# A change to a kernel

A Trainium2 kernel in raw Bass. Each change is traced through the code before it is run; then its result is given, and at the end why.

## The inputs

From the reference program:

~~~python
kernel_name = 'mk_flamingo_gated_d4_seqx_r8_b01a31'
~~~

The reference program's inputs, by name, type and shape:

~~~text
x: float32 [2, 512, 128]
ctx_768: float32 [2, 154, 96]
mask_1x1xSxS2_bk0: bool [1, 1, 512, 154]
g_xattn: float32 [4]
g_ffn: float32 [4]
L0_xattn_Wq: float32 [128, 1024]
L0_xattn_Wk: float32 [96, 1024]
L0_xattn_Wv: float32 [96, 1024]
L0_xattn_Wo: float32 [1024, 128]
L0_xattn_bo: float32 [128]
L0_ffn_weight: float32 [128, 128]
L0_ffn_bias: float32 [128]
L1_xattn_ln_gamma: float32 [128]
L1_xattn_ln_beta: float32 [128]
L1_xattn_Wq: float32 [128, 1024]
L1_xattn_Wkv: float32 [96, 2048]
L1_xattn_Wo: float32 [1024, 128]
L1_xattn_bo: float32 [128]
L1_ffn_sim_matrix: float32 [128, 16]
L1_ffn_gates: float32 [16]
L1_ffn_q_proj: float32 [16, 128, 64]
L1_ffn_k_proj: float32 [16, 128, 64]
L1_ffn_v_proj: float32 [16, 128, 64]
L1_ffn_o_proj: float32 [16, 64, 128]
L2_xattn_Wq: float32 [128, 128]
L2_xattn_Wk: float32 [128, 96]
L2_xattn_Wv: float32 [128, 96]
L2_xattn_Wo: float32 [128, 128]
L2_xattn_bo: float32 [128]
L2_ffn_shared_up: float32 [2, 64, 128]
L2_ffn_shared_down: float32 [2, 128, 64]
L2_ffn_routed_up: float32 [16, 64, 128]
L2_ffn_routed_down: float32 [16, 128, 64]
L2_ffn_router_w: float32 [16, 128]
L3_xattn_w_q: float32 [128, 128]
L3_xattn_b_q: float32 [128]
L3_xattn_w_k: float32 [96, 128]
L3_xattn_b_k: float32 [128]
L3_xattn_w_v: float32 [96, 128]
L3_xattn_b_v: float32 [128]
L3_xattn_w_o: float32 [128, 128]
L3_xattn_b_o: float32 [128]
L3_ffn_W_r: float32 [128, 128]
L3_ffn_W_k: float32 [128, 128]
L3_ffn_W_v: float32 [128, 128]
L3_ffn_mu_r: float32 [128]
L3_ffn_mu_k: float32 [128]
~~~

## The kernel

This version passes the check below. Parts that the changes do not touch are left out, as marked.

~~~python
import numpy as np
import concourse.bass as bass
from concourse import mybir
from concourse.alu_op_type import AluOpType as ALU
F32 = mybir.dt.float32
BF16 = mybir.dt.bfloat16
F16 = mybir.dt.float16
FP8 = mybir.dt.float8e4
U8 = mybir.dt.uint8
ACT = mybir.ActivationFunctionType
AX = mybir.AxisListType
P = 128
B, SEQ, C = 2, 512, 128
TILES = B * SEQ // P
TPB = SEQ // P
KEYS, KPAD = 154, 160
# ... lines 17 to 21 left out
MASKED_ROW = 1e29
# ... lines 23 to 26 left out
SCALE = [1.0 / float(np.sqrt(np.float32(d))) for d in DIM]
# ... lines 28 to 31 left out
    at = 0
# ... lines 33 to 36 left out
W128_GROUPS = [
# ... lines 38 to 40 left out
    [("wq2", 128), ("wo2", 128), ("wq3", 128), ("wo3", 128), ("bq3", 1), ("bk3", 1), ("muR", 1), ("muK", 1),
     ("router", 16), ("up", 1152), ("down", 1152), ("wr", 128), ("wk", 128), ("wv", 128)],
# ... lines 43 to 47 left out
GROUP_SHIFT = [0, 0, W128["wqT0"][0] - GROUP_AT[2], W128["wqT0"][0] + GROUP_AT[3] - GROUP_AT[2] - GROUP_AT[3]]
# ... lines 49 to 53 left out
def build(nc, x, w128, w96, rows, mask, cf32, cbf, out):
    def sb(name, shape, dt=F32):
        return nc.alloc_sbuf_tensor(name, shape, dt)
# ... lines 57 to 71 left out
    G = [sb(f"G{s}", [P, B, 16, KEYS]) for s in range(2)]
# ... lines 73 to 76 left out
    KT = sb("KT", [P, 2, B, KPAD])
# ... lines 78 to 104 left out
    YT = sb("YT", [P, B, 1 + SEQ])
# ... lines 106 to 125 left out
    bank = [psum[:, i, :] for i in range(8)]
    def w(name, n=None, off=0):
        at, size = W128[name]
        at += GROUP_SHIFT[max(i for i in range(4) if at >= GROUP_AT[i])]
        return w128_sb[:, at + off:at + off + (size if n is None else n)]
    def wc(name, n=None, off=0):
        at, size = W96[name]
        return w96_sb[0:CTX, at + off:at + off + (size if n is None else n)]
    at = W96["wk0"][0]
    ys, PC, PCT, ge = (w96_sb[:, at + i * 2 * SEQ:at + (i + 1) * 2 * SEQ].rearrange("p (s n) -> p s n", s=2) for i in range(4))
    def row(name):
        at, size = ROWS[name]
        return rows_sb[:, at:at + size]
    ident = cf_sb[:, 0:P]
    colmask = cf_sb[:, P:2 * P]
    remmask = cf_sb[:, 2 * P:2 * P + 32]
    rowmask = cf_sb[:, 2 * P + 32:2 * P + 40]
    hm2 = cf_sb[:, 2 * P + 40:2 * P + 44]
    identb = cb_sb[:, 0:P]
    causal = cb_sb[:, P:2 * P]
    sel2 = cb_sb[0:96, 2 * P:10 * P].rearrange("p (e m) -> p e m", e=8)
    selm = cb_sb[:, 10 * P:15 * P]
    in_x, in_rows, in_c, in_mask = (sem(n) for n in ("in_x", "in_rows", "in_c", "in_mask"))
    in_96 = [sem(f"in_96{i}") for i in range(5)]
    in_w = [sem(f"in_w{i}") for i in range(4)]
    in_wq0 = [sem(f"in_wq0_{i}") for i in range(3)]
    in_wo0 = [sem(f"in_wo0_{i}") for i in range(2)]
    out_done = sem("out_done")
    out_r = sem("out_r")
    in_r = [sem(f"in_r{i}") for i in range(6)]
    names = ("warm_ready", "setup_pool", "mask_ready", "tg_ready", "botg_ready", "w8_step", "w8_ready",
             "kv_psum", "k16_psum", "kt_sb", "vt_sb", "g_psum", "g_sb", "vo_psum", "vom_sb", "vor_sb", "wom_sb",
             "stats", "mvs", "ves", "rstds", "lnout", "fstats", "fmvs", "fves", "frstds", "flnout", "f0_upd", "f3_upd", "rwt_sb", "xt_psum", "xt_sb", "q_psum", "q_sb",
             "scores", "rawmax", "negmax", "exps", "recips", "probs", "pt_psum", "pt_sb", "pv", "xbias", "xupd",
             "f8", "f8b", "f8t_psum", "f8t_sb", "f0_psum", "f0_16", "f0_b",
# ... lines 161 to 167 stand in the diff
    def dve_ln_stats(dve, n, src):
        dve.bn_stats(st6[:, n % 2, :], src).then_inc(S["stats"], 1)
        dve.wait_ge(S["stats"], n + 1)
        dve.bn_aggr(mv[:, n % 2, :], st6[:, n % 2, :]).then_inc(S["mvs"], 1)
    def pool_ln(pool, n):
        pool.wait_ge(S["mvs"], n + 1)
        pool.tensor_scalar(ve[:, n % 2, :], mv[:, n % 2, 1:2], LN_EPS, 1.0, ALU.add, ALU.mult).then_inc(S["ves"], 1)
        pool.wait_ge(S["ves"], n + 1)
        pool.tensor_tensor(rstd[:, n % 2, :], ve[:, n % 2, :], half[:, :], ALU.pow).then_inc(S["rstds"], 1)
    def dve_ln_apply(dve, n, src, dst):
        dve.wait_ge(S["rstds"], n + 1)
        dve.tensor_scalar(dst, src, mv[:, n % 2, 0:1], rstd[:, n % 2, :], ALU.subtract, ALU.mult).then_inc(S["lnout"], 1)
    def dve_f_stats(dve, l, t):
        n = TILES * l + t
        if l == 0:
            dve.wait_ge(S["xupd"], 2 + t + 1)
        else:
            dve.wait_ge(S["xupd"], XUPD[l] + t + 3)
        dve.bn_stats(st6f[:, n % 2, :], X[:, t, :]).then_inc(S["fstats"], 1)
        dve.wait_ge(S["fstats"], n + 1)
        dve.bn_aggr(mvf[:, n % 2, :], st6f[:, n % 2, :]).then_inc(S["fmvs"], 1)
    def pool_f_ln(pool, l, t):
        n = TILES * l + t
        pool.wait_ge(S["fmvs"], n + 1)
        pool.tensor_scalar(vef[:, n % 2, :], mvf[:, n % 2, 1:2], LN_EPS, 1.0, ALU.add, ALU.mult).then_inc(S["fves"], 1)
        pool.wait_ge(S["fves"], n + 1)
        pool.tensor_tensor(rstdf[:, n % 2, :], vef[:, n % 2, :], half[:, :], ALU.pow).then_inc(S["frstds"], 1)
    def dve_f_apply(dve, l, t):
        n = TILES * l + t
        k = TILES * (l - 1) + t
# ... lines 198 to 202 left out
        dve.tensor_scalar(xf[:, n % 2, :], X[:, t, :], mvf[:, n % 2, 0:1], rstdf[:, n % 2, :], ALU.subtract, ALU.mult).then_inc(S["flnout"], 1)
# ... lines 204 to 220 left out
    def pe_pre16(pe):
        def kv(n):
            l, blk = divmod(n, HEAD2)
# ... lines 224 to 229 left out
            pe.matmul(kbank(n)[:, 0:B * KEYS], wc(f"wk{l}", 128, 128 * blk), ctx, start=True, stop=True).then_inc(S["k16_psum"], 1)
# ... lines 231 to 241 left out
        def g(n):
            l, blk = divmod(n, HEAD2)
            if n in (0, 1, 4):
                pe.wait_ge(in_wq0[(0, 1, 4).index(n)], 16)
            elif n == HEAD2:
                pe.wait_ge(in_w[1], 16)
# ... lines 248 to 300 left out
    def act_pre16(act):
        def kt(n):
# ... lines 303 to 305 left out
            act.activation(keys(n), kbank(n)[:, 0:B * KEYS].rearrange("p (b k) -> p b k", b=B), ACT.Copy,
                           scale=SCALE[n // HEAD2]).then_inc(S["kt_sb"], 1)
        def g(n):
            l, blk = divmod(n, HEAD2)
# ... lines 310 to 317 left out
        for p in range(PAIRS):
# ... lines 319 to 329 left out
            if p == 1:
                act.wait_ge(in_rows, 16)
                act.activation(tg[:, :], row("g"), ACT.Tanh).then_inc(S["tg_ready"], 1)
                act.activation(sg[:, :], row("gates"), ACT.Exp, scale=-1.0).then_inc(S["sg_e"], 1)
# ... lines 334 to 336 left out
    def dve_setup(dve, part):
# ... lines 338 to 340 left out
        if part == 0:
            dve.wait_ge(in_mask, 16)
            dve.tensor_scalar(maskb[:, :, :], mask_u8[:, :, :], -LOWEST, LOWEST, ALU.mult, ALU.add).then_inc(S["mask_ready"], 1)
        if part == 1:
# ... lines 345 to 349 left out
            dve.tensor_scalar(wt[2][:, 0:NE], sg[:, :], 1.0, None, ALU.add).then_inc(S["sg_1"], 1)
            dve.wait_ge(S["sg_1"], 1)
            dve.reciprocal(sg[:, :], wt[2][:, 0:NE]).then_inc(S["sg_ready"], 1)
        if part == 2:
            dve.wait_ge(in_w[0], 16)
# ... lines 355 to 362 left out
        if part == 4:
            step(8, dve.scalar_tensor_tensor(wt[0][:, :], wf[1][:, :], 2.0, wt[1][:, :], ALU.mult, ALU.mult))
            step(9, dve.tensor_scalar(wt[1][:, :], wt[1][:, :], -1.0, 1.0, ALU.mult, ALU.add))
            step(10, dve.tensor_tensor(wt[1][:, :], wf[0][:, :], wt[1][:, :], ALU.mult))
            dve.tensor_tensor(w8T[:, :], wt[0][:, :], wt[1][:, :], ALU.add).then_inc(S["w8_ready"], 1)
# ... lines 368 to 399 left out
    def pe_pre1_kv(pe, l):
# ... lines 401 to 409 left out
        pe.matmul(kbank[:, 0:B * KPAD], wc(f"wk{l}"), wc("ctx"), start=True, stop=True)
# ... lines 411 to 420 left out
    def pe_pre1_unit(pe, l, k):
        n = KV0[l]
        b, g = divmod(k, UNITS[l])
# ... lines 424 to 434 left out
    def act_pre1_kv(act, l):
        n = KV0[l]
        act.wait_ge(S["kv_psum"], n + 1)
        bias = w("bk3") if l == 3 else 0.0
        act.activation(KT[:, n % 2, :, :], bank[KV_BANK[l]][:, 0:B * KPAD].rearrange("p (b k) -> p b k", b=B), ACT.Identity,
                       bias=bias).then_inc(S["kt_sb"], 1)
    def act_pre1_unit(act, l, k):
        b, g = divmod(k, UNITS[l])
        act.wait_ge(S["vo_psum"], 16 + KM0[l] + k + 1)
        act.activation(VOM[l % 2][:, b, 4 * g:4 * g + 4, :], bank[UNIT_BANK[k]][:, :].rearrange("p (h c) -> p h c", h=4), ACT.Copy).then_inc(S["vom_sb"], 1)
    def pool_pre1_wo(pool):
        pool.wait_ge(in_w[3], 16)
        pool.tensor_tensor(WOM[:, :].rearrange("p (h c) -> p h c", h=4), w("wo2").unsqueeze(1).to_broadcast([P, 4, C]),
                           hm2.unsqueeze(2).to_broadcast([P, 4, C]), ALU.mult).then_inc(S["wom_sb"], 1)
    def dve_pre1_kv(dve, l):
        n = KV0[l]
        dve.wait_ge(S["kv_psum"], n + 1)
        if l == 3:
            vrow = row("bv3").unsqueeze(1).to_broadcast([P, 2 * B, C])
            dve.tensor_tensor(V3S[:, :, :, :].rearrange("p b m c -> p (b m) c"), bank[KV_BANK[l] + 1][:, :].rearrange("p (n c) -> p n c", c=C), vrow, ALU.add).then_inc(S["vt_sb"], 1)
        else:
            dve.tensor_copy(VT[:, n % 2, :, :], bank[KV_BANK[l] + 1][:, 0:B * KPAD].rearrange("p (b k) -> p b k", b=B)).then_inc(S["vt_sb"], 1)
    def pool_pre1_g2(pool):
        n = KV0[2]
        pool.wait_ge(S["kt_sb"], n + 1)
        for b in range(B):
            last = pool.tensor_tensor(G[0][:, b, 0:4, :], KT[:, n % 2, b, 0:KEYS].unsqueeze(1).to_broadcast([P, 4, KEYS]),
                                      hm2.unsqueeze(2).to_broadcast([P, 4, KEYS]), ALU.mult)
        last.then_inc(S["g_sb"], 1)
    K3 = [G[1][:, b, 0:8, :] for b in range(B)]
# ... lines 465 to 470 stand in the diff
        for b in range(B):
            pool.memset(K3R[b], 0.0)
            pool.tensor_tensor(K3[b], KT[:, n % 2, b, 0:KEYS].unsqueeze(1).to_broadcast([P, 8, KEYS]),
                               rowmask.unsqueeze(2).to_broadcast([P, 8, KEYS]), ALU.mult)
        pool.wait_ge(S["vt_sb"], n + 1)
        for b in range(B):
            last = pool.tensor_tensor(V3[b], V3S[:, b, 0, :].rearrange("p (r d) -> p r d", r=4).unsqueeze(2).to_broadcast([P, 4, 4, 32]),
                                      colmask.rearrange("p (j d) -> p j d", j=4).unsqueeze(1).to_broadcast([P, 4, 4, 32]), ALU.mult)
        last.then_inc(S["setup_pool"], 1)
        pool.wait_ge(S["setup_pool"], 2)
        for b in range(B):
            pool.tensor_tensor(K3R[b].rearrange("p (j k) -> p j k", j=4)[:, :, 0:KEYS - P],
                               K3[b][:, 0:4, P:KEYS], K3[b][:, 4:8, P:KEYS], ALU.add)
            last = pool.tensor_tensor(V3R[b], V3S[:, b, 1, :].rearrange("p (r d) -> p r d", r=4),
                                      remmask.unsqueeze(1).to_broadcast([P, 4, 32]), ALU.mult)
        last.then_inc(S["g_sb"], 1)
    def dve_pre1_unit(dve, l, k):
        b, g = divmod(k, UNITS[l])
        dve.wait_ge(S["vo_psum"], 16 + KM0[l] + k + 1)
        dve.tensor_copy(VOR[l % 2][:, b, g, :], bank[UNIT_BANK[k] + 1][:, 0:C]).then_inc(S["vor_sb"], 1)
    def sview(u):
        return [bank[2 * (u % 2) + i] for i in range(2)]
    def pe_scores(pe, l, t, g):
        u = UNIT0[l] + UNITS[l] * t + g
        a = TILES * l + t
        pe.wait_ge(S["exps"], u + 1)
        if g == 0:
            pe.wait_ge(S["q_sb"] if l >= 2 else S["xt_sb"], (a + 1) if l < 2 else (a - 2 * TILES + 1))
            if t == 0:
                pe.wait_ge(S["g_sb"], KV0[l + 1])
# ... lines 501 to 503 left out
        for i in range(2):
# ... lines 505 to 507 left out
            if l == 1:
                mm = pe.matmul(dst, identb, maskb[:, t % TPB, :].unsqueeze(1).to_broadcast([P, 2, KEYS]),
                               start=False, stop=True)
        mm.then_inc(S["scores"], 1)
    def dve_max(dve, l, t, g):
# ... lines 513 to 515 left out
        last = dve.tensor_reduce((nmr if l == 1 else nm)[:, u % 2, :].rearrange("p (i h) -> p i h", i=2),
                                 psum[:, 2 * (u % 2):2 * (u % 2) + 2, 0:2 * KEYS].rearrange("p i (h k) -> p i h k", h=2), AX.X, ALU.max, negate=True)
        if l == 1:
            last.then_inc(S["rawmax"], 1)
            dve.wait_ge(S["rawmax"], u - UNIT0[1] + 1)
            last = dve.tensor_scalar(nm[:, u % 2, :], nmr[:, u % 2, :], MASKED_ROW, None, ALU.min)
        last.then_inc(S["negmax"], 1)
# ... lines 523 to 533 left out
    def dve_norm(dve, l, t, g):
# ... lines 535 to 540 left out
        dve.tensor_tensor(NM[:, u % 2, :, :], E[:, u % 2, :, 0:P], r.to_broadcast([P, 4, P]), ALU.mult)
        dve.tensor_tensor(NR[:, u % 2, :, 0:KEYS - P], E[:, u % 2, :, P:KEYS], r.to_broadcast([P, 4, KEYS - P]), ALU.mult).then_inc(S["probs"], 1)
# ... lines 543 to 574 left out
    def pool_xbias(pool, l, t):
# ... lines 576 to 579 left out
        pool.tensor_tensor(X[:, t, :], X[:, t, :], bo_tg[:, l, :], ALU.add).then_inc(S["xbias"], 1)
    def dve_xupd(dve, l, t):
# ... lines 582 to 584 left out
        dve.scalar_tensor_tensor(X[:, t, :], bank[7][:, 0:C], tg[:, l:l + 1], X[:, t, :],
                                 ALU.mult, ALU.add).then_inc(S["xupd"], 1)
# ... lines 587 to 592 left out
    def dve_a_stats(dve, l, t):
        if xready(l, t):
            dve.wait_ge(S["f0_upd"] if l == 1 else S["xupd"], xready(l, t))
        elif t == 0:
# ... lines 597 to 622 left out
    def act_xT(act, l, t):
# ... lines 624 to 628 left out
        elif a - 2 * TILES >= 2:
            act.wait_ge(S["q_psum"], a - 2 * TILES - 1)
        src = bank[6 if a else 1][:, 0:P]
        if l == 1:
            act.activation(xT[:, t % 2, :], src, ACT.Identity, bias=w("beta"), scale=w("gamma")).then_inc(S["xt_sb"], 1)
# ... lines 634 to 647 left out
    def act_q(act, l, t):
# ... lines 649 to 652 left out
        if l == 3:
            act.wait_ge(S["scores"], UNIT0[3])
            if t >= 2:
                act.wait_ge(S["sr_psum"], t - 1)
        elif q >= 2:
            act.wait_ge(S["scores"], UNIT0[l] + UNITS[l] * (t - 1))
        src = qbank(l, t)
        if l == 3:
            act.activation(qT[:, t % 2, :], src, ACT.Identity, bias=bq_s[:, :], scale=SCALE[l]).then_inc(S["q_sb"], 1)
        else:
            act.activation(qT[:, t % 2, :], src, ACT.Copy, scale=SCALE[l]).then_inc(S["q_sb"], 1)
    bq_s = sb("bq_s", [P, 1])
    table = sb("table", [P, 1])
    def prepare(eng, kind, layers, i):
        per = UNITS[layers[0]]
        for p in ([i % 4] if per == 4 else (3, 2, 1, 0)):
            at, tile = divmod(i // 4 + 1 if per == 4 else i + 5 - p, TILES)
# ... lines 670 to 681 left out
    def attention(layers, eng, kind, first, last):
# ... lines 683 to 685 left out
        for i in range(first, n + last):
            if kind != "dve":
                prepare(eng, kind, layers, i)
                for at, l in enumerate(layers):
# ... lines 690 to 711 left out
            if kind == "dve":
# ... lines 713 to 715 left out
                for at, l in enumerate(layers):
# ... lines 717 to 721 left out
                for at, l in enumerate(layers):
# ... lines 723 to 730 left out
    def gate(eng, kind, l, b, i):
        if (l, b) not in GATE:
            return
        at = GATE[(l, b)]
# ... lines 735 to 738 left out
        if kind == "dve":
            for part, when in enumerate(at["a"]):
# ... lines 741 to 750 left out
    def tile_at(l, i, at):
        t, r = divmod(i - (UNITS[l] + 3) - at, UNITS[l])
# ... lines 753 to 777 left out
    def sim_norm(eng, kind, i):
        if kind == "dve" and i == 3:
            eng.wait_ge(in_w[2], 16)
# ... lines 781 to 803 left out
    def dve_f0_out(dve, t):
# ... lines 805 to 807 left out
        dve.tensor_tensor(ub[:, t % 2, :], u16[:, t % 2, :], row("ffn_bias"), ALU.add).then_inc(S["f0_b"], 1)
        dve.wait_ge(S["f0_b"], t + 1)
        dve.scalar_tensor_tensor(X[:, t, :], ub[:, t % 2, :], tg[:, 4:5], X[:, t, :], ALU.mult, ALU.add).then_inc(S["f0_upd"], 1)
# ... lines 811 to 826 left out
    def pe_y(pe, l, t):
        k = TILES * (l - 1) + t
        pe.wait_ge(S["flnout"], TILES * l + t + 1)
        bank6(pe, "y_sb", k + 1)
        pe.transpose(bank[6][:, 0:P], xf[:, t % 2, :], ident).then_inc(S["y_psum"], 1)
    def act_y(act, l, t):
        k = TILES * (l - 1) + t
        b, i = divmod(t, TPB)
        act.wait_ge(S["y_psum"], k + 1)
        act.activation(YT[:, b, 1 + i * P:1 + (i + 1) * P], bank[6][:, 0:P], ACT.Copy).then_inc(S["y_sb"], 1)
# ... lines 837 to 843 left out
    def pe_logits(pe, l, b):
# ... lines 845 to 848 left out
        pe.wait_ge(S["y_sb"], TILES * (l - 1) + TPB * (b + 1))
        bank6(pe, "gate", GATE_READ[m])
        for i in range(TPB):
            mm = pe.matmul(bank[6][:, i * NE:(i + 1) * NE], YT[:, b, 1 + i * P:1 + (i + 1) * P], weights, start=True, stop=True)
# ... lines 853 to 877 left out
    def sp_spread(sp, r):
        if r >= 6:
            sp.wait_ge(S["ys_ready"], r - 5)
        if r < OUT1:
            sp.dma_start(spread[r % 6], r_rows[r:r + 1, :].to_broadcast([P, SEQ])).then_inc(in_r[r % 6], 16)
        else:
            for h in range(2):
                at = 2 * (r - OUT1) + h
                sp.dma_start(spread[r % 6][64 * h:64 * h + 64, :], r_rows[at:at + 1, :].to_broadcast([64, SEQ])).then_inc(in_r[r % 6], 16)
# ... lines 887 to 890 left out
    def dve_split(dve, m):
# ... lines 892 to 895 left out
        dve.tensor_tensor(left[:, :, :], src, parts[0], ALU.subtract).then_inc(S["t3_step"], 1)
# ... lines 897 to 899 left out
        dve.tensor_tensor(parts[2], left[:, :, :], parts[1], ALU.subtract).then_inc(S["rw_ready"], 1)
# ... lines 901 to 923 left out
    def dve_gate1a(dve, b, part):
        link = gate_links(dve, 13 * b + (0, 3, 6)[part])
        lg, _, rp, fb, hard = (gt[i][:, :, :] for i in range(5))
        if part == 0:
# ... lines 928 to 931 left out
            link(dve.tensor_tensor(gt[6][:, :, :], lgp, rn[:, b, :, :].to_broadcast([P, TPB, NE]), ALU.mult))
            link(dve.tensor_tensor(lg, gt[6][:, :, :], sg[:, :].unsqueeze(1).to_broadcast([P, TPB, NE]), ALU.subtract))
            link(dve.tensor_scalar(gt[6][:, :, :], lg, 0.0, None, ALU.max))
        if part == 1:
            for i in range(TPB):
                last = dve.max(m8[:, i, :], gt[0][:, i, :])
            link(last)
            link(dve.tensor_copy(mr[:, :, 0:2], m8[:, :, 0:2]))
            for i in range(TPB):
                last = dve.match_replace(gt[2][:, i, :], mr[:, i, :], gt[0][:, i, :], -3e38)
            link(last)
        if part == 2:
            link(dve.tensor_scalar(col[0][:, :, :], m8[:, :, 0:1], 0.0, None, ALU.is_le))
            link(dve.tensor_scalar(fb, rp, -1e38, None, ALU.is_lt))
            link(dve.tensor_tensor(rp, fb, col[0][:, :, :].to_broadcast([P, TPB, NE]), ALU.mult))
            link(dve.tensor_scalar(hard, lg, 0.0, None, ALU.is_gt))
            link(dve.tensor_tensor(fb, rp, hard, ALU.add))
    def dve_gate1b(dve, b):
# ... lines 950 to 953 left out
        link(dve.tensor_reduce(col[1][:, :, 0], wgt, AX.X, ALU.add))
        dve.reciprocal(col[2][:, :, :], col[1][:, :, :]).then_inc(S["cr"], 1)
        dve.wait_ge(S["cr"], b + 1)
        dve.tensor_tensor(RW[b][:, :, :], wgt, col[2][:, :, :].to_broadcast([P, TPB, NE]), ALU.mult).then_inc(S["rw"], 1)
# ... lines 958 to 970 left out
    def first2(eng, kind, o):
# ... lines 972 to 976 left out
        elif kind == "pool":
# ... lines 978 to 981 left out
        elif 9 <= o <= 12:
# ... lines 983 to 997 left out
    weighted = [ys[:, 0, :], ys[:, 1, :], ge[:, 0, :], ge[:, 1, :]]
# ... lines 999 to 1023 left out
    def dve_f1_weigh(dve, r):
# ... lines 1025 to 1027 left out
        dve.tensor_tensor(weighted[r % 4], YT[:, r // NE, 1:], spread[r % 6], ALU.mult).then_inc(S["ys_ready"], 1)
    def dve_f1_qkv(dve, b):
        for p in range(NE // 2):
# ... lines 1031 to 1035 left out
            elif p:
# ... lines 1037 to 1063 left out
    def act_f1_queries(act, b):
# ... lines 1065 to 1067 left out
        act.activation(q1[:, :], bank[1][0:64, :], ACT.Copy, scale=0.125).then_inc(S["q1_sb"], 1)
    def pe_f1_slot(pe, b, s):
        if 0 <= s - 3 < TPB:
            pe_f1_turn(pe, b, s - 3)
        if 0 <= s - 2 < TPB:
# ... lines 1073 to 1077 left out
            for j in range(i + 1):
                mm = pe.matmul(bank[7][:, 0:64], PCT[:, k % 2, j * P:(j + 1) * P], v1[:, j, :], start=(j == 0), stop=(j == i))
            mm.then_inc(S["ca_psum"], 1)
        if 0 <= s - 1 < TPB:
# ... lines 1082 to 1088 left out
            for j in range(i + 1):
                mm = pe.transpose(bank[1][:, j * P:(j + 1) * P], PC[:, k % 2, j * P:(j + 1) * P], ident)
# ... lines 1091 to 1104 left out
    def dve_f1_slot(dve, b, s):
        if 0 <= s - 2 < TPB:
# ... lines 1107 to 1114 left out
            dve.tensor_scalar(adup[:, :, :], bank[7][:, 0:64].unsqueeze(1).to_broadcast([P, 2, 64]), col[2][:, i, :], None,
# ... lines 1116 to 1120 left out
    def act_f1_slot(act, b, s):
# ... lines 1122 to 1125 left out
        if 0 <= s - 1 < TPB:
# ... lines 1127 to 1131 left out
            act.activation(PCT[:, k % 2, 0:(i + 1) * P], bank[1][:, 0:(i + 1) * P], ACT.Copy).then_inc(S["ct_sb"], 1)
        if s < TPB:
# ... lines 1134 to 1137 left out
            act.activation(PC[:, k % 2, 0:(s + 1) * P], bank[0][:, 0:(s + 1) * P], ACT.Exp, bias=col[3][:, s, :],
                           accum_out=col[1][:, s, :]).then_inc(S["cexp"], 1)
    FILL = {0: ("kv2", "turn", "unit0"), 1: ("unit1",), 2: ("kv3", "ahead"), 3: (0, 1), 4: (2, 3), 5: (4, 5), 6: (6,)}
    def fill(eng, kind, s):
        for what in FILL[s]:
# ... lines 1143 to 1146 left out
            elif what in ("kv2", "kv3"):
                {"pe": pe_pre1_kv, "act": act_pre1_kv, "dve": dve_pre1_kv}[kind](eng, int(what[2]))
            elif what in ("unit0", "unit1"):
                {"pe": pe_pre1_unit, "act": act_pre1_unit, "dve": dve_pre1_unit}[kind](eng, 2, int(what[4]))
            elif what == "ahead":
# ... lines 1152 to 1154 left out
            elif kind == "pe":
                pe_f1_out(eng, what)
            elif kind == "dve":
# ... lines 1158 to 1174 left out
    def pe_f1_out(pe, o):
        b, e = divmod(o, 8)
# ... lines 1177 to 1184 left out
    def dve_f1_out(dve, o):
        b, e = divmod(o, 8)
# ... lines 1187 to 1198 left out
    def dve_xupd_batch(dve, b, gate, src=5):
        dve.scalar_tensor_tensor(X[:, TPB * b:TPB * (b + 1), :], bank[src][:, :].rearrange("p (t c) -> p t c", t=TPB),
                                 tg[:, gate:gate + 1], X[:, TPB * b:TPB * (b + 1), :], ALU.mult, ALU.add).then_inc(S["xupd"], 1)
    def dve_gate2a(dve, b):
# ... lines 1203 to 1207 left out
        link(dve.tensor_tensor(gt[0][:, :, :], lgp, col[0][:, :, :].to_broadcast([P, TPB, NE]), ALU.subtract))
    def dve_gate2b(dve, b, part):
        m = 2 + b
        link = gate_links(dve, 26 + 6 * b + (2, 4)[part])
        if part == 0:
            dve.wait_ge(S["gate_act"], m + 1)
            link(dve.tensor_reduce(col[1][:, :, 0], gt[1][:, :, :], AX.X, ALU.add))
            dve.reciprocal(col[2][:, :, :], col[1][:, :, :]).then_inc(S["cr"], 1)
            dve.wait_ge(S["cr"], 10 + b + 1)
            link(dve.tensor_tensor(gt[2][:, :, :], gt[1][:, :, :], col[2][:, :, :].to_broadcast([P, TPB, NE]), ALU.mult))
        if part == 1:
            for i in range(TPB):
                last = dve.max(m8[:, i, :], gt[2][:, i, :])
            link(last)
            link(dve.tensor_copy(mr[:, :, 0:4], m8[:, :, 0:4]))
            for i in range(TPB):
                last = dve.match_replace(gt[3][:, i, :], mr[:, i, :], gt[2][:, i, :], 0.0)
            last.then_inc(S["cnorm"], 1)
            dve.wait_ge(S["cnorm"], b + 1)
            dve.tensor_tensor(RW[b][:, :, :], gt[2][:, :, :], gt[3][:, :, :], ALU.subtract).then_inc(S["rw"], 1)
# ... lines 1228 to 1264 left out
    def f2_side(eng, kind, n):
# ... lines 1266 to 1286 left out
        first3(eng, kind, *divmod(n, NUP))
    NF2 = B * NUP
    up_bank = [bank[0], bank[1], bank[4]]
    up_out = [ge[:, 0, :], ge[:, 1, :], PCT[:, 0, :]]
# ... lines 1291 to 1295 left out
    def pe_f2(pe):
        def up(n):
            b, k = divmod(n, NUP)
            if n >= 3:
                pe.wait_ge(S["gelu_ready"], n - 2)
            if k == 0:
                pe.wait_ge(S["y_sb"], TILES + TPB * (b + 1))
            pe.matmul(up_bank[n % 3][:, :], w("up", 128, 128 * k), YT[:, b, 1:], start=True, stop=True).then_inc(S["up_psum"], 1)
        def down(n):
            b, k = divmod(n, NUP)
            if k == 0:
                pe.wait_ge(S["gelu_ready"], n + 1)
# ... lines 1308 to 1310 left out
            else:
                pe.wait_ge(S["ys_ready"], r2(n) + 1)
                src = ys[:, q2(n) % 2, :]
# ... lines 1314 to 1321 left out
        for n in range(NF2):
            if n + 2 < NF2:
                up(n + 2)
            b, k = divmod(n + 1, NUP)
# ... lines 1326 to 1331 left out
            if n == NF2 - 2:
                pe.wait_ge(S["gelu_ready"], NF2 - 1)
                pe_s3(pe, 0, 0)
    def act_f2(act):
        def gelu(n):
            act.wait_ge(S["up_psum"], n + 1)
# ... lines 1338 to 1342 left out
            act.activation(up_out[n % 3], up_bank[n % 3][:, :], ACT.Gelu).then_inc(S["gelu_ready"], 1)
# ... lines 1344 to 1350 left out
    def dve_f2(dve):
        def weigh(n):
# ... lines 1353 to 1357 left out
            dve.wait_ge(S["gelu_ready"], n + 1)
# ... lines 1359 to 1361 left out
            dve.tensor_tensor(ys[:, q2(n) % 2, :], up_out[n % 3], rbank(r)[:, :] if selected(r) else spread[r % 6], ALU.mult).then_inc(S["ys_ready"], 1)
# ... lines 1363 to 1383 left out
    def pe_s3(pe, t, g):
# ... lines 1385 to 1388 left out
        if t:
            pe.wait_ge(S["max3"], 1 if (t, g) == (1, 0) else 3 * t + g)
        if g == 0 and t >= 5:
            pe.wait_ge(S["f3_u"], t - 4)
# ... lines 1393 to 1396 left out
        mm.then_inc(S["s3"], 1)
    def dve_max3(dve, t, g):
        dve.wait_ge(S["s3"], 3 * t + g + 1)
        n = HEADS3[g].stop - HEADS3[g].start
        dst = nm3[:, t % 2, :].rearrange("p (i h) -> p i h", i=2)[:, :, HEADS3[g]]
        at = s3_bank(t, g)
        dve.tensor_reduce(dst, psum[:, at:at + 2, 0:n * KEYS].rearrange("p i (h k) -> p i h k", h=n), AX.X, ALU.max,
                          negate=True).then_inc(S["max3"], 1)
    def dve_nhl(dve, t):
        both = nhl[t % 2].rearrange("p (r s h) -> p r s h", r=4, s=2)
        src = nm3[:, t % 2, :].unsqueeze(1).to_broadcast([P, 4, 16])
        dve.wait_ge(S["max3"], 3 * t + 3)
        if t >= 2:
            dve.wait_ge(S["mt_psum"], t - 1)
        dve.tensor_copy(both[:, :, 0, :], src).then_inc(S["nh3"], 1)
        dve.wait_ge(S["nh3"], t + 1)
        dve.tensor_tensor(both[:, :, 1, :], src, both[:, :, 0, :], ALU.subtract).then_inc(S["nhl3"], 1)
    y3_psum, mT_psum = bank[6][:, P:2 * P], bank[6][:, 0:64].bitcast(BF16)
    rk3_psum, xT3_psum = bank[6][:, 0:2 * P], bank[6][:, 2 * P:3 * P]
# ... lines 1416 to 1418 left out
    def end2(i):
        return (S["xt_psum"], 2 + 3 * TILES + i + 2) if i + 1 < TILES else (S["f3_rk"], i - 3)
    def end3(i):
        return (S["y_psum"], 2 * TILES + i - 2) if i >= 3 else (S["q_psum"], TILES + i + 2)
    def pe_free1(pe, i):
        pe.wait_ge(S["q_sb"], TILES + min(i + 1, TILES))
        if i >= 4:
            pe.wait_ge(S["y_sb"], 2 * TILES + i - 3)
    def pe_free2(pe, i):
        if i == 0:
            pe.wait_ge(S["q_sb"], TILES + 1)
        if 1 <= i <= TILES:
            pe.wait_ge(S["mt_sb"], i)
    def pe_free3(pe, i):
        if i >= 4:
            pe.wait_ge(S["f3_relu"], i - 3)
    def pe_mt(pe, t):
        pe.wait_ge(S["nhl3"], t + 1)
        pe.transpose(mT_psum, nhl[t % 2], identb).then_inc(S["mt_psum"], 1)
    def act_mt(act, t):
        act.wait_ge(S["mt_psum"], t + 1)
        if t >= 2:
            act.wait_ge(S["sr_psum"], t - 1)
        act.activation(mT[t % 2], mT_psum, ACT.Copy).then_inc(S["mt_sb"], 1)
# ... lines 1443 to 1453 left out
    def act_q3(act, t):
# ... lines 1455 to 1457 left out
        if t >= 3:
            act.wait_ge(S["sr_psum"], t - 2)
        act.activation(qT[:, t % 3, :], q3_psum, ACT.Identity, bias=bq_s[:, :], scale=SCALE[3]).then_inc(S["q_sb"], 1)
    def pe_st(pe, t):
        pe.wait_ge(S["mt_sb"], t + 1)
        if t == 0:
            pe.wait_ge(S["xupd"], BASE3)
        else:
            pe.wait_ge(S["ex3"], 3 * t)
# ... lines 1467 to 1471 left out
        mm.then_inc(S["st_psum"], 1)
    def pe_sr(pe, t):
        pe.wait_ge(S["ex3"], 3 * t + 2)
# ... lines 1475 to 1478 left out
        mm.then_inc(S["sr_psum"], 1)
    def act_st(act, t):
        act.wait_ge(S["st_psum"], t + 1)
        if t >= 2:
            act.wait_ge(S["pv3"], 2 * t - 2)
        for i in range(2):
            act.activation(P3[:, t % 2, 8 * i * P:8 * (i + 1) * P], psum[:, 2 + 2 * i:4 + 2 * i, :].rearrange("p b q -> p (b q)"),
                           ACT.Exp).then_inc(S["ex3"], 1)
    def act_sr(act, t):
        act.wait_ge(S["sr_psum"], t + 1)
        act.activation(P3R[:, t % 2, :].rearrange("p (r q) -> p r q", r=4), psum[:, 2:6, 0:P], ACT.Exp).then_inc(S["ex3"], 1)
    LAST = TILES - 1
    def pv3_at(t, part):
        return bank[1][:, 0:C] if (t, part) == (LAST, 0) else bank[7][:, part * C:(part + 1) * C]
    def pe_pv3(pe, t, part):
        if part == 1:
            pe.wait_ge(S["ex3"], 3 * t + 3)
            if t == 0:
                pe.wait_ge(S["xupd"], BASE3)
            else:
                pe.wait_ge(S["o3"], t)
            if t == LAST:
                pe.wait_ge(S["xupd"], BASE3 + t)
        else:
            pe.wait_ge(S["xupd"], BASE3 + t)
            if t == LAST:
                pe.wait_ge(S["max3"], 3 * TILES)
# ... lines 1506 to 1510 left out
                pe.matmul(o[row4[r], :], lhs, P3[:, t % 2, (4 * r + j) * P:(4 * r + j + 1) * P], start=(j == 0), stop=False)
        for r in range(4):
            mm = pe.matmul(o[row4[r], :], V3R[b][:, r, :] if part == 0 else remmask, P3R[:, t % 2, r * P:(r + 1) * P], start=False, stop=True)
        mm.then_inc(S["pv3"], 1)
    def dve_rden(dve, t):
        dve.wait_ge(S["pv3"], 2 * t + 1)
        dve.reciprocal(rden[t % 2], bank[7][:, C:2 * C]).then_inc(S["rc3"], 1)
    def dve_o3(dve, t):
        dve.wait_ge(S["pv3"], 2 * t + 2)
        dve.wait_ge(S["rc3"], t + 1)
        if t >= 2:
            dve.wait_ge(S["wo3_psum"], t - 1)
        dve.tensor_tensor(oT[t % 2], pv3_at(t, 0), rden[t % 2], ALU.mult).then_inc(S["o3"], 1)
    def pe_wo3(pe, t):
        pe.wait_ge(S["o3"], t + 1)
        if t < LAST - 1:
            pe.wait_ge(S["rc3"], t + 2)
        pe.matmul(bank[5][:, 0:P] if t == LAST else wo3_at, oT[t % 2], w("wo3"), start=True, stop=True).then_inc(S["wo3_psum"], 1)
    def dve_xupd3(dve, t):
        dve.wait_ge(S["wo3_psum"], t + 1)
        dve.wait_ge(S["xbias"], 3 * TILES + t + 1)
        dve.scalar_tensor_tensor(X[:, t, :], bank[5][:, 0:P] if t == LAST else wo3_at, tg[:, 3:4], X[:, t, :], ALU.mult, ALU.add).then_inc(S["xupd"], 1)
    def pool_f3_apply(pool, t):
        n = 3 * TILES + t
        pool.wait_ge(S["frstds"], n + 1)
        pool.wait_ge(S["y_psum"], 2 * TILES + t - 1)
        pool.tensor_scalar(xf[:, n % 2, :], X[:, t, :], mvf[:, n % 2, 0:1], rstdf[:, n % 2, :], ALU.subtract, ALU.mult).then_inc(S["flnout"], 1)
    def dve_f3_apply(dve, t):
        n = 3 * TILES + t
        dve.wait_ge(S["frstds"], n + 1)
        dve.wait_ge(S["y_psum"], 2 * TILES + t - 1)
# ... lines 1542 to 1547 stand in the diff
        act.wait_ge(S["y_psum"], 2 * TILES + t + 1)
        act.activation(YT[:, b, 1 + i * P:1 + (i + 1) * P], bank[2][:, 0:P] if t == LAST else y3_psum, ACT.Copy).then_inc(S["y_sb"], 1)
    mu2 = w128_sb[:, W128["muR"][0] + GROUP_SHIFT[3]:W128["muR"][0] + GROUP_SHIFT[3] + 2]
    def pool_f3_mix(pool, t):
        b, i = divmod(t, TPB)
        pool.wait_ge(S["y_sb"], 2 * TILES + t + 1)
        if t >= 2:
            pool.wait_ge(S["f3_rk"], t - 1)
        before, now = YT[:, b, i * P:(i + 1) * P], YT[:, b, 1 + i * P:1 + (i + 1) * P]
        step, part = PC[:, t % 2, 0:C], PC[:, t % 2, C:3 * C].rearrange("p (m q) -> p m q", m=2)
        pool.tensor_tensor(step, now, before, ALU.subtract).then_inc(S["f3_a"], 1)
        pool.wait_ge(S["f3_a"], 2 * t + 1)
        pool.tensor_tensor(part, step.unsqueeze(1).to_broadcast([P, 2, C]), mu2.unsqueeze(2).to_broadcast([P, 2, C]), ALU.mult).then_inc(S["f3_a"], 1)
# ... lines 1561 to 1583 stand in the diff
        else:
            act.wait_ge(*end2(t + 4))
# ... lines 1586 to 1593 stand in the diff
    def pe_f3_v(pe, t):
        pe.wait_ge(S["f3_k2"], t + 1)
        pe.wait_ge(S["max3"], 3 * min(t + 5, TILES))
        if t >= 1:
            pe.wait_ge(S["f3_u"], t)
        pe.matmul(bank[4][:, 0:P] if t == LAST else fv3_psum, ge[:, t % 2, C:2 * C], w("wv"), start=True, stop=True).then_inc(S["f3_v"], 1)
    def dve_f3_out(dve, t):
        dve.wait_ge(S["f3_v"], t + 1)
        dve.scalar_tensor_tensor(PCT[:, t % 2, C:2 * C], PCT[:, t % 2, 0:C], 1.0, bank[4][:, 0:P] if t == LAST else fv3_psum, ALU.add, ALU.mult).then_inc(S["f3_u"], 1)
        dve.wait_ge(S["f3_u"], t + 1)
        dve.scalar_tensor_tensor(X[:, t, :], PCT[:, t % 2, C:2 * C], tgh[:, :], X[:, t, :], ALU.mult, ALU.add).then_inc(S["f3_upd"], 1)
    def pe_warm(pe, dst, n):
        for i in range(n):
            pe.matmul(dst, identb, cb_sb[:, 0:512], start=True, stop=True)
    def pe_attention3(pe):
        pe.wait_ge(S["gelu_ready"], NF2)
        pe.wait_ge(S["xupd"], BASE3 - 1)
        pe_s3(pe, 0, 1)
        pe_s3(pe, 0, 2)
        pe_s3(pe, 1, 0)
        pe.wait_ge(S["xupd"], BASE3)
        pe_free1(pe, 1)
        pe_mt(pe, 0)
        pe_warm(pe, bank[7], 2)
        pe_free2(pe, 1)
        pe_xT3(pe, 2)
        pe_st(pe, 0)
        pe_s3(pe, 1, 1)
        pe_q3(pe, 2)
        pe_warm(pe, bank[7], 3)
        pe_s3(pe, 1, 2)
        pe_sr(pe, 0)
        for i in range(2, TILES + 1):
            s3, st, pv, wo, y = tiles(i, i - 1, i - 2, i - 3, i - 4)
            after = i + 1 < TILES
            if s3:
                pe_s3(pe, i, 0)
            pe_free1(pe, i)
            if st:
                pe_mt(pe, i - 1)
            if pv:
                pe_pv3(pe, i - 2, 1)
            if s3:
                pe_s3(pe, i, 1)
            pe_free2(pe, i)
            if y:
                pe_f3_rk(pe, i - 4)
            if after:
                pe_xT3(pe, i + 1)
            if wo:
                pe_wo3(pe, i - 3)
            if st:
                pe_st(pe, i - 1)
            if s3:
                pe_s3(pe, i, 2)
            if pv:
                pe_pv3(pe, i - 2, 0)
            pe_free3(pe, i)
            if y:
                pe_f3_v(pe, i - 4)
            if after:
                pe_q3(pe, i + 1)
            if wo:
                pe_y3(pe, i - 3)
            if i == TILES:
                pe_wo3(pe, 6)
            if st:
                pe_sr(pe, i - 1)
        pe_warm(pe, bank[1], 1)
        pe_pv3(pe, 7, 1)
        pe_pv3(pe, 7, 0)
# ... lines 1665 to 1679 stand in the diff
        for i in range(1, TILES + 1):
            _, st, _, wo, y = tiles(i, i - 1, i - 2, i - 3, i - 4)
            after = i + 1 < TILES
            if st:
                act_mt(act, i - 1)
            if y:
                act_f3(act, i - 4)
            if after:
                act_xT3(act, i + 1)
            if y:
                act_f3_square(act, i - 4)
            if st:
                act_st(act, i - 1)
            if after:
                act_q3(act, i + 1)
            if wo:
                act_y3(act, i - 3)
            if st:
                act_sr(act, i - 1)
# ... lines 1699 to 1709 stand in the diff
        dve_max3(dve, 0, 2)
        dve_nhl(dve, 0)
        for i in range(1, TILES + 1):
            s3, _, pv, wo, y = tiles(i, i - 1, i - 2, i - 3, i - 4)
            if i + 1 < TILES:
                dve_a_apply(dve, 3, i + 1)
            if s3:
                dve_max3(dve, i, 0)
            if pv:
                dve_rden(dve, i - 2)
            if s3:
                dve_max3(dve, i, 1)
            if wo:
                dve_xupd3(dve, i - 3)
                dve_f_stats(dve, 3, i - 3)
            if i + 2 < TILES:
                dve_a_stats(dve, 3, i + 2)
            if s3:
                dve_max3(dve, i, 2)
                dve_nhl(dve, i)
            if pv:
                dve_o3(dve, i - 2)
            if i == TILES:
                dve_xupd3(dve, 6)
                dve_f_stats(dve, 3, 6)
            if y:
                dve_f3_out(dve, i - 4)
        dve_f3_apply(dve, 6)
        dve_rden(dve, 7)
# ... lines 1739 to 1749 stand in the diff
        for i in range(1, TILES + 1):
            wo = 0 <= i - 3 < TILES
            if wo:
                pool_f_ln(pool, 3, i - 3)
                pool_f3_apply(pool, i - 3)
            if i + 2 < TILES:
                pool_ln(pool, ln_index(3, i + 2))
            if i == TILES:
                pool_f_ln(pool, 3, 6)
            if wo:
                pool_f3_mix(pool, i - 3)
            if i + 1 < TILES:
                pool_xbias(pool, 3, i + 1)
        pool_f_ln(pool, 3, 7)
    with nc.Block() as block:
        @block.sync
        def _(sp):
            def load(i):
                at, to, shift = GROUP_AT[i], GROUP_AT[i + 1], GROUP_SHIFT[i]
                sp.dma_start(w128_sb[:, at + shift:to + shift], w128[:, at:to]).then_inc(in_w[i], 16)
            def load96(i, *spans):
                for lo, n in spans:
                    sp.dma_start(w96_sb[0:CTX, lo:lo + n], w96[:, lo:lo + n]).then_inc(in_96[i], 16)
            k0, v0, k1_, v1_, rest = (W96[n][0] for n in ("wk0", "wv0", "wk1", "wv1", "wk2"))
            def load0(name, sem_, at, to):
                lo = W128[name][0]
                sp.dma_start(w128_sb[:, lo + at:lo + to], w128[:, lo + at:lo + to]).then_inc(sem_, 16)
            load96(0, (0, k0), (v0, 128))
            load96(1, (k0 + 128, 384), (v0 + 128, 384))
            load0("wo0", in_wo0[0], 0, 512)
            sp.dma_start(rows_sb[:, :], rows.to_broadcast([P, NROWS])).then_inc(in_rows, 16)
# ... lines 1781 to 1786 left out
            sp.dma_start(w128_sb[:, 0:W128["wqT0"][0]], w128[:, 0:W128["wqT0"][0]]).then_inc(in_w[0], 16)
# ... lines 1788 to 1792 left out
            sp.wait_ge(S["g_psum"], 16)
            sp.wait_ge(S["vo_psum"], 16)
            load(2)
            for r in range(R2 + 16):
                if r in (0, NE):
                    sp_rows(sp, r // NE)
                if r in (R2, R2 + 8):
                    sp_rows(sp, 2 + (r - R2) // 8)
                if not selected(r):
                    sp_spread(sp, r)
            done = 0
            for upto in (TPB, TILES - 1, TILES):
                sp.wait_ge(S["f3_upd"], upto)
                sp.dma_start(out.rearrange("b (t p) c -> p (b t) c", p=P)[:, done:upto, :], X[:, done:upto, :]).then_inc(out_done, 16)
                done = upto
            sp.wait_ge(out_done, 16 * 3)
        @block.gpsimd
        def _(pool):
            pool.memset(half[:, :], -0.5)
            pool.memset(half4[:, :], -0.5)
            pool.memset(NR[:, :, :, :], 0.0)
            pool.memset(RW3[:, :, :, :], 0.0)
            pool.memset(YT[:, :, 0:1], 0.0)
            pool.memset(mr[:, :, :], 3e38).then_inc(S["setup_pool"], 1)
            pool.wait_ge(S["setup_pool"], 1)
            attention([0, 1], pool, "pool", -4, 4)
            rest1(pool, "pool")
            pool_pre1_g2(pool)
            for o in range(8, 16):
                first2(pool, "pool", o)
# ... lines 1823 to 1828 stand in the diff
        @block.scalar
        def _(act):
            k0, q0 = W96["wk0"][0], W128["wqT0"][0]
            act.dma_start(w96_sb[0:CTX, k0:k0 + 128], w96[:, k0:k0 + 128]).then_inc(in_96[0], 16)
            for i, (at, to) in enumerate(((0, 128), (128, 512))):
                act.dma_start(w128_sb[:, q0 + at:q0 + to], w128[:, q0 + at:q0 + to]).then_inc(in_wq0[i], 16)
            act.sem_inc(S["exps"], 2)
            act.sem_inc(S["pt_sb"], 2)
            act_pre16(act)
            attention([0, 1], act, "act", 1, 4)
            for b in range(B):
                act_f1_qkv(act, b)
            f1_second(act, "act")
            attention([2], act, "act", -1, 1)
            a2_tail(act, "act")
            act_f2(act)
            act_attention3(act)
        @block.vector
        def _(dve):
            dve.memset(warm[:, :], 0.0).then_inc(S["warm_ready"], 1)
            dve.sem_inc(S["xupd"], 2)
            dve_pre16(dve)
            dve.wait_ge(S["setup_pool"], 1)
            attention([0, 1], dve, "dve", 1, 4)
            for b in range(B):
                dve_f1_qkv(dve, b)
                if b == 0:
                    dve.wait_ge(in_w[3], 16)
                    dve.tensor_scalar(bq_s[:, :], w("bq3"), SCALE[3], None, ALU.mult)
            f1_second(dve, "dve")
# ... lines 1859 to 1877 left out
def layout(i):
# ... lines 1879 to 1883 left out
    parts = {
# ... lines 1885 to 1896 left out
        "wr": f("L3_ffn_W_r").T, "wk": f("L3_ffn_W_k").T, "wv": f("L3_ffn_W_v").T,
# ... lines 1898 to 1921 left out
    at = 2 * P
# ... lines 1923 to 1941 left out
~~~

## The check

Each version is built for the chip and then run in the instruction-level simulator with its race detector on. The run must end, and the outputs must be finite and agree with the reference within bounds. A version can fail by a data race, a semaphore race, a deadlock, NaN or inf, wrong values, a read of memory that it has not written, or a refusal by the build. The simulator fills memory that was never written with NaN and refuses most reads of bytes that still belong to an earlier tile.

## Change 1, to the kernel above

~~~diff
--- before.py
+++ after.py
@@ -161,7 +161,7 @@
              "y_psum", "y_sb", "sq", "sqs", "rns", "lg_psum", "gate", "gate_act", "rw", "rw_ready", "rwt_psum", "rt_psum", "rt_sb", "t3_step",
              "r_psum", "ys_ready", "qkv_psum", "qk_sb", "qk_turned", "v_sb", "q1_sb", "k1_sb", "cs", "cmax", "cexp", "cnorm", "ct_psum", "ct_sb", "ca_psum", "cr", "adup_ready",
              "at_psum", "at_sb", "o_psum", "sim_sq", "sim_psum", "sim_ve", "sim_pw", "sim_ready", "sg_e", "sg_1", "sg_ready",
-             "s3", "max3", "nh3", "nhl3", "mt_psum", "mt_sb", "st_psum", "sr_psum", "ex3", "pv3", "rc3", "o3", "wo3_psum", "up_psum", "gelu_ready", "f3_a", "f3_b", "f3_rk", "f3_r", "f3_relu", "f3_k2", "f3_v", "f3_u")
+             "s3", "max3", "nh3", "nhl3", "mt_psum", "mt_sb", "st_psum", "sr_psum", "ex3", "pv3", "rc3", "o3", "wo3_psum", "up_psum", "gelu_ready", "mixw", "f3_a", "f3_b", "f3_k", "f3_rk", "f3_r", "f3_relu", "f3_k2", "f3_v", "f3_u")
     S = {n: sem(n) for n in names}
     def ln_index(l, t, second=False):
         return [0, 8, 24, 32][l] + (2 * t + second if l == 1 else t)
@@ -465,6 +465,14 @@
     K3R = [G[1][:, b, 8, 0:P] for b in range(B)]
     V3 = [VOM[1][:, b, 0:4, :].rearrange("p r (j d) -> p r j d", j=4) for b in range(B)]
     V3R = [VOR[1][:, b, 0, :].rearrange("p (r d) -> p r d", r=4) for b in range(B)]
+    MIXW = sb("mixw", [P, 4, C])
+    def pool_mix_weights(pool):
+        pool.wait_ge(in_w[3], 16)
+        for m, name in enumerate(("wr", "wk")):
+            pool.tensor_tensor(MIXW[:, m, :], w(name), mu2[:, m:m + 1].to_broadcast([P, C]), ALU.mult).then_inc(S["mixw"], 1)
+        pool.wait_ge(S["mixw"], 2)
+        for m, name in enumerate(("wr", "wk")):
+            pool.tensor_tensor(MIXW[:, 2 + m, :], w(name), MIXW[:, m, :], ALU.subtract).then_inc(S["mixw"], 1)
     def pool_pre1_3(pool):
         n = KV0[3]
         pool.wait_ge(S["kt_sb"], n + 1)
@@ -1542,6 +1550,8 @@
         dve.tensor_scalar(xf[:, n % 2, :], X[:, t, :], mvf[:, n % 2, 0:1], rstdf[:, n % 2, :], ALU.subtract, ALU.mult).then_inc(S["flnout"], 1)
     def pe_y3(pe, t):
         pe.wait_ge(S["flnout"], 3 * TILES + t + 1)
+        if t == LAST:
+            pe.wait_ge(S["f3_relu"], LAST)
         pe.transpose(bank[2][:, 0:P] if t == LAST else y3_psum, xf[:, t % 2, :], ident).then_inc(S["y_psum"], 1)
     def act_y3(act, t):
         b, i = divmod(t, TPB)
@@ -1561,23 +1571,24 @@
         pool.wait_ge(S["f3_a"], 2 * t + 2)
         pool.tensor_tensor(ys[:, t % 2, 0:2 * C].rearrange("p (m q) -> p m q", m=2), part, before.unsqueeze(1).to_broadcast([P, 2, C]),
                            ALU.add).then_inc(S["f3_b"], 1)
-    def dve_f3_mix(dve, t):
-        b, i = divmod(t, TPB)
-        dve.wait_ge(S["y_sb"], 2 * TILES + t + 1)
-        dve.wait_ge(S["f3_rk"], t - 1)
-        dve.wait_ge(S["f3_b"], t)
-        before, now = YT[:, b, i * P:(i + 1) * P], YT[:, b, 1 + i * P:1 + (i + 1) * P]
-        dve.tensor_tensor(PC[:, t % 2, 0:C], now, before, ALU.subtract).then_inc(S["f3_a"], 1)
-        dve.wait_ge(S["f3_a"], t + 7)
-        for m in range(2):
-            last = dve.scalar_tensor_tensor(ys[:, t % 2, m * C:(m + 1) * C], PC[:, t % 2, 0:C], mu2[:, m:m + 1], before, ALU.mult, ALU.add)
-        last.then_inc(S["f3_b"], 1)
-    def rk_psum(t):
-        return bank[3][:, 0:2 * P] if t == LAST else bank[4][:, 0:2 * P] if t == LAST - 2 else rk3_psum
+    def r3_psum(t):
+        return bank[5][:, P:2 * P] if t == LAST else bank[2][:, P:2 * P] if t == LAST - 1 else bank[4][:, P:2 * P] if t == LAST - 2 else rk3_psum[:, C:2 * C]
+    def k3_psum(t):
+        return bank[3][:, 0:P] if t == LAST else bank[4][:, 0:P] if t == LAST - 2 else rk3_psum[:, 0:C]
     def pe_f3_rk(pe, t):
+        if t >= LAST - 1:
+            b, i = divmod(t, TPB)
+            before, now = YT[:, b, i * P:(i + 1) * P], YT[:, b, 1 + i * P:1 + (i + 1) * P]
+            pe.wait_ge(S["y_sb"], 2 * TILES + t + 1)
+            pe.wait_ge(S["mixw"], 4)
+            pe.matmul(k3_psum(t), MIXW[:, 1, :], now, start=True, stop=False)
+            pe.matmul(k3_psum(t), MIXW[:, 3, :], before, start=False, stop=True).then_inc(S["f3_k"], 1)
+            pe.matmul(r3_psum(t), now, MIXW[:, 0, :], start=True, stop=False)
+            pe.matmul(r3_psum(t), before, MIXW[:, 2, :], start=False, stop=True).then_inc(S["f3_rk"], 1)
+            return
         pe.wait_ge(S["f3_b"], t + 1)
-        pe.matmul(rk_psum(t)[:, 0:C], w("wk"), ys[:, t % 2, C:2 * C], start=True, stop=True)
-        pe.matmul(rk_psum(t)[:, C:2 * C], ys[:, t % 2, 0:C], w("wr"), start=True, stop=True).then_inc(S["f3_rk"], 1)
+        pe.matmul(k3_psum(t), w("wk"), ys[:, t % 2, C:2 * C], start=True, stop=True)
+        pe.matmul(r3_psum(t), ys[:, t % 2, 0:C], w("wr"), start=True, stop=True).then_inc(S["f3_rk"], 1)
     def act_f3(act, t):
         if t >= LAST - 2:
             act.wait_ge(S["f3_rk"], t + 1)
@@ -1586,8 +1597,13 @@
         if t >= 2:
             act.wait_ge(S["f3_v"], t - 1)
             act.wait_ge(S["f3_u"], t - 1)
-        act.activation(ge[:, t % 2, 0:C], rk_psum(t)[:, 0:C], ACT.Relu).then_inc(S["f3_r"], 1)
-        act.activation(PCT[:, t % 2, 0:C], rk_psum(t)[:, C:2 * C], ACT.Tanh, scale=0.5).then_inc(S["f3_relu"], 1)
+        if t < LAST - 1:
+            act.activation(ge[:, t % 2, 0:C], k3_psum(t), ACT.Relu).then_inc(S["f3_r"], 1)
+        act.activation(PCT[:, t % 2, 0:C], r3_psum(t), ACT.Tanh, scale=0.5).then_inc(S["f3_relu"], 1)
+    def dve_f3_square(dve, t):
+        dve.wait_ge(S["f3_k"], t - LAST + 2)
+        dve.wait_ge(S["f3_v"], t - 1)
+        dve.scalar_tensor_tensor(ge[:, t % 2, C:2 * C], k3_psum(t), 0.0, k3_psum(t), ALU.max, ALU.mult).then_inc(S["f3_k2"], 1)
     def act_f3_square(act, t):
         act.wait_ge(S["f3_r"], t + 1)
         act.activation(ge[:, t % 2, C:2 * C], ge[:, t % 2, 0:C], ACT.Square).then_inc(S["f3_k2"], 1)
@@ -1665,15 +1681,14 @@
         pe_y3(pe, 6)
         pe_wo3(pe, 7)
         pe_f3_rk(pe, 5)
-        pe_warm(pe, bank[7], 2)
+        pe_f3_rk(pe, 6)
         pe_f3_v(pe, 5)
         pe_warm(pe, bank[7], 2)
         pe_y3(pe, 7)
-        pe_f3_rk(pe, 6)
+        pe_f3_v(pe, 6)
         pe_warm(pe, bank[7], 1)
         pe_f3_rk(pe, 7)
-        pe_f3_v(pe, 6)
-        pe_warm(pe, bank[7], 2)
+        pe_warm(pe, bank[7], 1)
         pe_f3_v(pe, 7)
     def act_attention3(act):
         act.activation(table[:, :], half[:, :], ACT.Exp)
@@ -1699,11 +1714,9 @@
         act_y3(act, 6)
         act_f3(act, 5)
         act_f3_square(act, 5)
+        act_f3(act, 6)
         act_y3(act, 7)
-        act_f3(act, 6)
-        act_f3_square(act, 6)
         act_f3(act, 7)
-        act_f3_square(act, 7)
     def dve_attention3(dve):
         dve_a_stats(dve, 3, 2)
         dve_max3(dve, 0, 1)
@@ -1739,11 +1752,11 @@
         dve_o3(dve, 7)
         dve_xupd3(dve, 7)
         dve_f_stats(dve, 3, 7)
-        dve_f3_mix(dve, 6)
+        dve_f3_square(dve, 6)
         dve_f3_apply(dve, 7)
         dve_f3_out(dve, 5)
-        dve_f3_mix(dve, 7)
         dve_f3_out(dve, 6)
+        dve_f3_square(dve, 7)
         dve_f3_out(dve, 7)
     def pool_attention3(pool):
         pool_ln(pool, ln_index(3, 2))
@@ -1823,6 +1836,7 @@
             attention([2], pool, "pool", -1, 1)
             a2_tail(pool, "pool")
             pool_pre1_3(pool)
+            pool_mix_weights(pool)
             for n in range(NF2):
                 f2_side(pool, "pool", n)
             pool_attention3(pool)
~~~

### Trace

1. Hunks in order.
 - Names: adds semaphores `mixw` and `f3_k`.
 - `MIXW`: a new SBUF tensor [P, 4, C] F32, 2048 bytes per partition, filled by `pool_mix_weights` from `wr`, `wk` and `mu2`.
 - `pe_y3`: for t == 7, adds a wait of `f3_relu` >= 7.
 - `dve_f3_mix` and `rk_psum` are removed. `r3_psum` and `k3_psum` are added: t=5 uses bank 4 for both, t=6 puts k in bank 6 [0:128] and r in bank 2 [128:256], t=7 puts k in bank 3 [0:128] and r in bank 5 [128:256].
 - `pe_f3_rk`: for t >= 6, four matmuls straight from `YT`, with increments of `f3_k` and `f3_rk`.
 - `act_f3`: no Relu for t >= 6.
 - `dve_f3_square` is new; it reads `k3_psum(t)` and increments `f3_k2`.
 - The PE, ACT and DVE tails are reordered. Pool calls `pool_mix_weights` after `pool_pre1_3`.

2. Is the algebra the same? The old mix was before + mu*(now - before). Contracting it with W gives (W*mu) on now plus (W - W*mu) on before. `MIXW[:, 0]` and `MIXW[:, 2]` hold the `wr` pair, `MIXW[:, 1]` and `MIXW[:, 3]` the `wk` pair. mu is per partition, which is the contracted channel. `mu2[:, 0:1]` is muR and matches `wr`. The operand order for k (weights stationary) and r (data stationary) is kept. The values agree.

3. Who writes `MIXW` before PE reads it? Pool waits on `in_w[3]`, the semaphore already used for `wo2` and `bq3` in the same group as muR, wr and wk. Two products bring `mixw` to 2, the wait for 2 precedes the subtracts, and these bring it to 4. `pe.wait_ge(S["mixw"], 4)` covers all four slices. All the operands are in SBUF, as GpSimd needs. `mu2` is bound later in `build` but before the call.

4. Accumulation groups: for t=6, k opens with `start=True` in bank 6 and closes with the next matmul, then r does so in bank 2. No other group is open between them, and TensorE matmuls complete in program order, so clearing a bank's bits harms nothing.

5. Bank 6 at t=6: the earlier reader is `act_y3(6)`. PE waits `y_sb` >= 16+6+1 = 23, which that activation raises. Bank 2: ACT's `act_st(7)` and `act_sr(7)` reads come before `act_y3(6)` in ACT order, so the same wait covers them. Then `pe_y3(7)` writes bank 2 [0:128] while `act_f3(6)` may read [128:256]. The added `f3_relu` >= 7 is met by Tanh number 7, which is t=6. That closes the pair.

6. Bank 5 at t=7: DVE reads bank 5 [0:128] in `dve_xupd3(7)`. PE waits `y_sb` >= 24, reached only after `dve_f3_apply(7)`, `pe_y3(7)` and `act_y3(7)`, all later. Bank 3 was last read by `act_st(7)` and `act_sr(7)`, also earlier. Which banks `fv3_psum` and `wo3_at` lie in is left out.

7. Waits that went with the removed block: `dve_f3_mix` held `y_sb`, `f3_rk`, `f3_b` >= t and `f3_a` >= t+7. The `f3_b` >= t wait ordered DVE's increments behind Pool's on a shared semaphore. The data waits are replaced on PE by `y_sb`. Pool still mixes tiles 0 to 5, so `f3_b` reaches 6 for `pe_f3_rk(5)`.

8. Does `f3_k2` have such an ordering now? ACT squares tiles 0 to 5 (values 1 to 6) and DVE squares tiles 6 and 7. `dve_f3_square(6)` waits `f3_k` >= 6-7+2 = 1 and `f3_v` >= 5.
 - `f3_k` = 1 comes from `pe_f3_rk(6)`, which needs `y_sb` 23 from `act_y3(6)`. That precedes `act_f3(5)` and `act_f3_square(5)` on ACT.
 - `f3_v` = 5 is `pe_f3_v(4)`, which needed `f3_k2` >= 5, not 6.
 - Nothing orders DVE's square of tile 6 behind ACT's square of tile 5.

9. Effect: with `f3_k2` at 5, DVE may increment it to 6 first. `pe_f3_v(5)` waits `f3_k2` >= 6, `max3` >= 24 and `f3_u` >= 5. The last is raised by `dve_f3_out(4)` and says nothing of ACT's square. The matmul could then read `ge[:, 1, C:2 * C]` before it is rewritten. Different increments can meet this wait, so a semaphore race is present in the printed lines.

10. Operand legality of the new DVE instruction: `dve.scalar_tensor_tensor(ge[...], k3_psum(t), 0.0, k3_psum(t), ALU.max, ALU.mult)`. Both tensor inputs are the same PSUM view (bank 6 at t=6, bank 3 at t=7). The Trainium skill's PSUM page states that a VectorE instruction may take at most one tensor input from PSUM, and that a second is read as zeros without an error. The exceptions are pointer scalars and the match pairs; 0.0 is an immediate and the second view is a full [128, 128] stream. The printed neighbours keep the rule: `dve_f3_out` pairs `PCT` in SBUF with one PSUM operand, and `dve_xupd3` pairs PSUM with `X`. This instruction breaks it on every schedule.

11. Deadlock check: `pe_f3_v(5)` needs ACT's square(5), which needs `f3_rk` 6, issued earlier. `dve_f3_out(5)` needs `f3_v` 6. `dve_f3_apply(7)` follows square(6), which needs only `f3_k` 1. `act_f3(6)` needs `f3_rk` 7, `f3_v` 5 and `f3_u` 5, all earlier. `act_f3(7)` needs `f3_v` 6 and `f3_u` 6, from `dve_f3_out(5)`. No cycle.

12. Weighing: two faults stand. The two-PSUM-input operand is illegal whatever the timing and would be met when the kernel is built, before any run. The shared `f3_k2` count is a semaphore race met only once it runs. If the build lets the operand through, the race is the expected failure, with wrong values behind it. The forecast is a refusal by the build.

Verdict before the run: the build refuses it (chance of passing: 6 in 100).

### Result

The version was refused by the build.

~~~text
AssertionError: scalar_tensor_tensor: in0 and in1 cannot both be in PSUM; an instruction reads at most one non-scalar input from PSUM (copy one to SBUF first)
  line 1860, in build: @block.vector
  line 1877, in _: dve_attention3(dve)
  line 1755, in dve_attention3: dve_f3_square(dve, 6)
  line 1606, in dve_f3_square: dve.scalar_tensor_tensor(ge[:, t % 2, C:2 * C], k3_psum(t), 0.0, k3_psum(t), ALU.max, ALU.mult).then_inc(S["f3_k2"], 1)
~~~

## Trying a fix

Step 10 found this: lines 1755 and 1606 are `dve_f3_square(dve, 6)` and its doubled `k3_psum(t)`. The repair needs an SBUF Relu copy, then the square, keeping the work on DVE. Step 9's `f3_k2` race and an unordered Tanh before `dve_f3_out(7)` need waits too.

~~~diff
--- before.py
+++ after.py
@@ -1604,5 +1604,8 @@
         dve.wait_ge(S["f3_k"], t - LAST + 2)
         dve.wait_ge(S["f3_v"], t - 1)
-        dve.scalar_tensor_tensor(ge[:, t % 2, C:2 * C], k3_psum(t), 0.0, k3_psum(t), ALU.max, ALU.mult).then_inc(S["f3_k2"], 1)
+        dve.wait_ge(S["f3_k2"], t)
+        dve.tensor_scalar(ge[:, t % 2, 0:C], k3_psum(t), 0.0, None, ALU.max).then_inc(S["f3_r"], 1)
+        dve.wait_ge(S["f3_r"], t + 1)
+        dve.tensor_tensor(ge[:, t % 2, C:2 * C], ge[:, t % 2, 0:C], ge[:, t % 2, 0:C], ALU.mult).then_inc(S["f3_k2"], 1)
     def act_f3_square(act, t):
         act.wait_ge(S["f3_r"], t + 1)
@@ -1616,4 +1619,5 @@
     def dve_f3_out(dve, t):
         dve.wait_ge(S["f3_v"], t + 1)
+        dve.wait_ge(S["f3_relu"], t + 1)
         dve.scalar_tensor_tensor(PCT[:, t % 2, C:2 * C], PCT[:, t % 2, 0:C], 1.0, bank[4][:, 0:P] if t == LAST else fv3_psum, ALU.add, ALU.mult).then_inc(S["f3_u"], 1)
         dve.wait_ge(S["f3_u"], t + 1)
~~~

Each DVE instruction now has at most one PSUM input. `f3_k2` >= 6 puts DVE's increments of `f3_r` and `f3_k2` after ACT's six and frees both halves of `ge`. ACT reaches square 5 without `dve_f3_square(6)`, so no cycle appears. `f3_relu` >= 8 orders the last Tanh before `dve_f3_out(7)`, which `f3_v` no longer did. The risk left is a bank clash through `fv3_psum` or `wo3_at`, whose lines are left out. Chance of passing: 84 in 100.

The patched version passed the check.

The run confirms the build and the check; the patched version was not run on a chip. The patch cures the faults and keeps the square on DVE, giving up its overlap with ACT's square 5. The `f3_relu` wait is needed only at tile 7, and no hunk was run alone.

## Why change 1 failed

The deciding rule is that a VectorE instruction reads at most one tensor input from PSUM, even where both operands are one view; the Trainium skill's PSUM page states it. Before the change ACT's `Relu` read PSUM alone and left its result in SBUF for `Square`. The build refuses the failing version, so nothing of it reaches a chip.

A second rule concerns a count that two engines raise. An increment is safe for a `wait_ge` that does not count it if it is ordered after the wait or after the increments counted. ACT's program order gave that to `f3_k2`, and also put each Tanh before the square that `f3_v` depends on. Both orders went when the last squares moved to DVE.

The trace in hindsight. The forecast of a build refusal was right, and step 10 decided it. Step 11 is false in "which needs only `f3_k` 1": the function also waits `f3_v` >= t - 1, that is 5. The no-cycle finding survives, since `pe_f3_v(4)` raises it.

The second fault, of steps 8 and 9, was never run, because the build stopped first. The patched version closes it with the `f3_k2` >= t wait.

The trace missed a third, also not run: `dve_f3_out(7)` reads the Tanh result in `PCT` with no wait implying `f3_relu` 8. Tile 6 was covered, since `pe_y3(7)` waits `f3_relu` >= 7 ahead of `pe_f3_v(6)` on PE. The patched version adds the wait for every tile. Step 6 leaves two bank locations open.

To carry over. When a step moves from ScalarE to VectorE as one fused two-tensor instruction, check that at most one tensor input is in PSUM, even if both name the same view. Then recheck every wait that relied on the old engine's order, both for shared counts and for its other outputs.
